# A change to a kernel

A Trainium2 kernel in raw Bass. Each change is traced through the code before it is run; then its result is given, and at the end why.

## The inputs

From the reference program:

~~~python
kernel_name = 'mk_adj_resnorm_d4_adj_r2_64a9f6'
~~~

The reference program's inputs, by name, type and shape:

~~~text
x: float32 [64, 128, 128]
adj: int32 [64, 128, 128]
nodemask: float32 [64, 128]
L0_gnn_W_fwd: float32 [128, 128]
L0_gnn_W_bwd: float32 [128, 128]
L0_gnn_W_loop: float32 [128, 128]
L0_gnn_Wg_fwd: float32 [128, 128]
L0_gnn_Wg_bwd: float32 [128, 128]
L0_gnn_Wg_loop: float32 [128, 128]
L0_gnn_b_fwd: float32 [39, 128]
L0_gnn_b_bwd: float32 [39, 128]
L0_gnn_b_loop: float32 [1, 128]
L0_gnn_bg_fwd: float32 [39, 128]
L0_gnn_bg_bwd: float32 [39, 128]
L0_gnn_bg_loop: float32 [1, 128]
L1_gnn_W: float32 [128, 128]
L1_gnn_a_1: float32 [128, 1]
L1_gnn_a_2: float32 [128, 1]
L1_gnn_a_12: float32 [128, 128]
L1_gnn_W_1: float32 [128, 128]
L1_gnn_W_2: float32 [128, 128]
L2_gnn_Wq: float32 [128, 128]
L2_gnn_bq: float32 [128]
L2_gnn_Wk: float32 [128, 128]
L2_gnn_bk: float32 [128]
L2_gnn_Wv: float32 [128, 128]
L2_gnn_bv: float32 [128]
L2_gnn_Wo: float32 [128, 128]
L2_gnn_bo: float32 [128]
L3_gnn_W: float32 [128, 128]
L3_gnn_a: float32 [32]
~~~

## The kernel

This version passes the check below. Parts that the changes do not touch are left out, as marked.

~~~python
from contextlib import ExitStack
import concourse.bass as bass
from concourse import mybir
F32 = mybir.dt.float32
BF16 = mybir.dt.bfloat16
I32 = mybir.dt.int32
ALU = mybir.AluOpType
ACT = mybir.ActivationFunctionType
AX = mybir.AxisListType
GRAPHS, N, D = 64, 128, 128
LAYERS = 4
G = 4
BATCHES = GRAPHS // G
W = G * D
HEADS = 8
HD = D // HEADS
HP = 32
# ... lines 18 to 23 left out
def need(eng, sem, value):
    if not isinstance(value, int) or value > 0:
        eng.wait_ge(sem, value)
def need_or(eng, sem, value, before, count):
    if isinstance(value, int) and value <= 0:
        eng.wait_ge(before, count)
    else:
        eng.wait_ge(sem, value)
# ... lines 32 to 34 left out
def real(b):
    return not isinstance(b, int) or 0 <= b < BATCHES
def every_batch(eng, body, before=False, after=0):
    for b in range(-1 if before else 0, BATCHES + after):
        body(b, b % 2, b // 2)
def later_layers(layer1, layer2, layer3):
# ... lines 41 to 44 left out
    for t in range(3):
        layer1(BATCHES + 1 + t)
# ... lines 47 to 54 left out
def build(nc, t, out):
    ctx = ExitStack()
    with ctx:
        def sb(name, shape, dt=F32):
            return ctx.enter_context(nc.sbuf_tensor(name, shape, dt))
        sems = {}
        def sem(name):
            if name not in sems:
                sems[name] = ctx.enter_context(nc.semaphore(name))
            return sems[name]
# ... lines 65 to 67 left out
        bank = [pair[i // 2][:, i % 2 * 512:i % 2 * 512 + 512] for i in range(8)]
        def cols(i, n=D):
            return slice(i * n, i * n + n)
        identf = sb("identf", [128, 128])
        identb = sb("identb", [128, 128], BF16)
        center = sb("center", [128, 128])
        headmask = sb("headmask", [128, HEADS])
        sel1 = sb("sel1", [128, HEADS * 128], BF16)
        sel2 = sb("sel2", [128, HEADS * 128], BF16)
        neghalf = sb("neghalf", [128, G])
        NAT = ["L0_gnn_W_loop", "L0_gnn_Wg_loop", "L1_gnn_W", "L1_gnn_a_12", "L2_gnn_Wq", "L2_gnn_Wk",
               "L2_gnn_Wv", "L2_gnn_Wo", "L3_gnn_W", "L0_gnn_W_fwd", "L0_gnn_Wg_fwd", "L0_gnn_W_bwd",
               "L0_gnn_Wg_bwd"]
        nat_all = sb("nat_all", [128, len(NAT) * 128])
        nat = {n: nat_all[:, cols(i)] for i, n in enumerate(NAT)}
        hg_w = {k: sb(f"hg_w_{k}", [128, 2 * D]) for k in ("loop", "fwd", "bwd")}
        hg_bias = sb("hg_bias", [128, 2 * D])
        bias_rest = sb("bias_rest", [128, 2 * D])
        bias_part = sb("bias_part", [128, 2 * D], BF16)
# ... lines 87 to 92 stand in the diff
        bk2 = sb("bk2", [128, 2])
        bvo = sb("bvo", [128, D])
        bo2 = sb("bo2", [128, D])
        bo_part = sb("bo_part", [128, D], BF16)
        bo3 = sb("bo3", [128, W], BF16)
        bo_row = sb("bo_row", [128, D])
        a3_row = sb("a3_row", [128, 2 * HD])
        w12 = sb("w12", [128, 2 * D])
        w12c = sb("w12c", [128, 2 * D])
        w1T = sb("w1T", [128, 128])
        a12T = sb("a12T", [128, 128])
        a12w = sb("a12w", [128, 128])
        bil = sb("bil", [128, 128])
        wa1 = sb("wa1", [128, 128])
        gT = {k: sb(f"gT_{k}", [128, 128]) for k in ("loop", "fwd", "bwd")}
        qT_w = sb("qT_w", [128, 128])
        kT_w = sb("kT_w", [128, 128])
        vT_w = sb("vT_w", [128, 128])
        oT_w = sb("oT_w", [128, 128])
# ... lines 112 to 114 left out
        X = sb("X", [128, GRAPHS * D])
        mask1 = sb("mask1", [128, GRAPHS * N], BF16)
        mask2 = sb("mask2", [128, GRAPHS * N], BF16)
        top = sb("top", [128, BATCHES])
        topmost = sb("topmost", [128, 1])
        toprow = sb("toprow", [1, 1])
        flag = sb("flag", [1, 1], I32)
        gx = sb("gx", [128, D])[:]
        xg = sb("xg", [128, D])
        xT = [sb(f"xT{s}", [128, W]) for s in range(2)]
# ... lines 125 to 138 left out
        elu = [sb(f"elu{s}", [128, W]) for s in range(2)]
# ... lines 140 to 144 left out
        y2x = [sb(f"y2x{s}", [128, G * (D + 1)]) for s in range(2)]
# ... lines 146 to 151 left out
        on = [arena[:, cols(14 + i, W)] for i in range(2)]
        onT = y2[0]
        t3 = kk
        vx = [sb(f"vx{s}", [128, G * HEADS * HP]) for s in range(2)]
# ... lines 156 to 161 left out
        def v3(ap, a):
            return ap.rearrange("p (a c) -> p a c", a=a)
        def x_of(b):
            return X[:, bass.ts(b, W)]
        def adj_of(b):
            return adj[:, bass.ts(b, W)]
        def heads_of(mask, b, g):
            return mask[:, bass.ts(G * b + g, N)].unsqueeze(1).broadcast_to([128, HQ, N])
# ... lines 170 to 181 left out
        def out_bank(b):
            return bank[6] if b < BATCHES - 2 else bank[4]
        prep = []
        def add(dst, lhsT, rhs=None, after=-1):
            prep.append((dst, lhsT, rhs, after))
            return len(prep) - 1
        add(hg_w["loop"][:, 0:D], nat["L0_gnn_W_loop"])
        p = add(gT["loop"][:], nat["L0_gnn_Wg_loop"])
# ... lines 190 to 222 stand in the diff
                    last = nc.tensor.matmul(o, lhsT, rhs, start=True, stop=True)
                last.then_inc(sem("prep_mm"), 1)
            pe.wait_ge(sem("prep"), steps[-1] + 1)
# ... lines 226 to 228 left out
        ghg, gvals = hg[0][:, 0:4 * D], vals[0][:, 0:2 * D]
        gbias = lk[0][:, 0:4 * D]
        gsum = arena[:, 0:GRAPHS * D]
# ... lines 232 to 240 stand in the diff
                eng.wait_ge(sem("G_again"), 16 * BATCHES)
        def general_steps(eng, step, bias=None):
            step(0, 0, True, 0)
            with eng.Fori(1, GRAPHS) as g:
                step(g, g, True, 0)
            with eng.Fori(0, RELS) as r:
                if bias:
# ... lines 248 to 254 stand in the diff
                    for i, n in enumerate(("b_fwd", "bg_fwd", "b_bwd", "bg_bwd")):
                        src = t[f"L0_gnn_{n}"][bass.ds(r, 1), :].rearrange("a d -> (a d)").partition_broadcast(128)
                        sp.dma_start(gbias[:, cols(i)], src).then_inc(sem("G_bias"), 16)
                def load(i, g, loop, r):
                    need(sp, sem("G_sum"), i)
                    sp.dma_start(gx, t["x"][bass.ds(g, 1)].rearrange("g n d -> (g n) d")).then_inc(sem("G_x"), 16)
                    sp.dma_start(ga, t["adj"][bass.ds(g, 1)].rearrange("g n d -> (g n) d")).then_inc(sem("G_adj"), 16)
                general_steps(sp, load, bias)
                def again(g):
                    sp.wait_ge(sem("G_sum"), STEPS)
                    need(sp, sem("G_y"), g)
                    sp.dma_start(gx, t["x"][bass.ds(g, 1)].rearrange("g n d -> (g n) d")).then_inc(sem("G_x"), 16)
                    sp.wait_ge(sem("G_norm"), g + 1)
                    sp.dma_start(X[:, bass.ts(g, D)], xg[:]).then_inc(sem("G_kept"), 16)
                again(0)
                with sp.Fori(1, GRAPHS) as g:
                    again(g)
# ... lines 272 to 284 stand in the diff
                dve.wait_ge(sem("G_rel"), 2)
                def bias(r):
                    dve.wait_ge(sem("G_onehot"), GRAPHS * (r + 1))
                    dve.wait_ge(sem("G_bias"), 64 * (r + 1))
                    nc.vector.tensor_scalar(rel[:], rel[:], 1.0, None, ALU.add).then_inc(sem("G_rel"), 1)
                def step(i, g, loop, r):
# ... lines 291 to 299 left out
                    if loop:
                        nc.vector.tensor_tensor(ghg[:, 0:2 * D], bank[2][:, 0:2 * D], hg_bias[:], ALU.add).then_inc(sem("G_hg"), 1)
# ... lines 302 to 305 left out
                    h = v3(ghg, 4)
                    nc.vector.tensor_tensor(v3(gvals, 2)[:, 0:n, :], h[:, 0:2 * n:2, :], h[:, 1:2 * n:2, :], ALU.mult)\
                      .then_inc(sem("G_vals"), 1)
                    dve.wait_ge(sem("G_z_mm"), i + 1)
                    total = gsum[:, bass.ts(g, D)]
# ... lines 311 to 314 left out
                general_steps(dve, step, bias)
                def norm(g):
# ... lines 317 to 319 left out
                    nc.vector.scalar_tensor_tensor(yb[0][:, 0:D], gsum[:, bass.ts(g, D)], 0.0, gx, ALU.max, ALU.add)\
# ... lines 321 to 325 left out
                    dve.drain()
                    nc.vector.tensor_scalar(gln[:, 0:1], gmv[:, 0:1], -1.0, None, ALU.mult)
                    nc.vector.tensor_scalar(gln[:, 1:2], gmv[:, 1:2], EPS, None, ALU.add).then_inc(sem("G_stats"), 1)
# ... lines 329 to 343 stand in the diff
                at = slice(32 * part, 32 * part + 1)
                dve.wait_ge(sem("bo_set"), 2 + 2 * part)
                nc.vector.tensor_copy(bo_part[:], bo2[:]).then_inc(sem("bo_set"), 1)
                dve.wait_ge(sem("bo_set"), 3 + 2 * part)
                nc.vector.tensor_copy(v3(bo3[at, :], G), bo_part[at, :].unsqueeze(1).broadcast_to([1, G, D]))
                nc.vector.tensor_tensor(bo2[:], bo2[:], bo_part[:], ALU.subtract).then_inc(sem("bo_set"), 1)
            for half in range(2):
                nc.vector.tensor_tensor(v3(a3_prod[:, cols(half)], HEADS), v3(nat["L3_gnn_W"], HEADS),
# ... lines 352 to 374 stand in the diff
                    pe.wait_ge(sem("G_adjf"), i + 1)
                    nc.tensor.transpose(bank[0][:, 0:128], gx, identf[:])
                    nc.tensor.transpose(bank[1][:, 0:128], gaf, identf[:]).then_inc(sem("G_T_mm"), 1)
                    pe.wait_ge(sem("G_onehot"), i + 1)
                    if loop:
                        mm(bank[2][:, 0:2 * D], gxT, hg_w["loop"][:], start=True, stop=True).then_inc(sem("G_hg_mm"), 1)
                    else:
                        mm(bank[2][:, 0:2 * D], gxT, hg_w["fwd"][:], start=True, stop=True)
                        mm(bank[2][:, 2 * D:4 * D], gxT, hg_w["bwd"][:], start=True, stop=True).then_inc(sem("G_hg_mm"), 1)
                    pe.wait_ge(sem("G_vals"), i + 1)
                    if loop:
                        mm(bank[3][:, 0:D], onehot[:, N:2 * N], gvals[:, 0:D], start=True, stop=True).then_inc(sem("G_z_mm"), 1)
                    else:
# ... lines 388 to 395 stand in the diff
                    pool.wait_ge(sem("G_stats"), g + 1)
                    nc.gpsimd.tensor_tensor(gln[:, 2:3], gln[:, 1:2], neghalf[:, 0:1], ALU.pow)
                    pool.drain()
                    nc.gpsimd.tensor_scalar(xg[:], yb[0][:, 0:D], gln[:, 0:1], gln[:, 2:3], ALU.add, ALU.mult)\
                      .then_inc(sem("G_norm"), 1)
# ... lines 401 to 407 stand in the diff
                sp.dma_start(v3(x_of(b), G), t["x"][bass.ts(b, G)].rearrange("g n d -> n g d"))\
# ... lines 409 to 415 stand in the diff
            sp.wait_ge(sem("stored"), 16 * BATCHES)
        def norm_pow(pool, L, b, s, turn):
            pool.wait_ge(sem(f"L{L}_stats_done"), b + 1)
            nc.gpsimd.tensor_tensor(ln[s][:, 2 * G:3 * G], ln[s][:, G:2 * G], neghalf[:], ALU.pow)
# ... lines 420 to 426 left out
        def norm_pool(pool, L, b, s, turn):
            norm_pow(pool, L, b, s, turn)
            norm_scale(L, b, s, range(G))
        def y_slot_free(dve, L, b):
            if L == 3:
                if b < 2:
                    dve.wait_ge(sem("L2_norm_done"), BATCHES - 1 + b)
                need(dve, sem("L3_norm_done"), b - 3)
            elif b < 2:
                if L > 0:
                    dve.wait_ge(sem(f"L{L - 1}_norm_done"), BATCHES - 1 + b)
# ... lines 438 to 443 left out
        def stats_done(dve, L, s):
# ... lines 445 to 448 left out
            m = v3(mv[s][:], G)
# ... lines 450 to 452 left out
        def stats_dve(dve, L, b, s):
            stats_nodes(dve, L, b, s, range(G))
# ... lines 455 to 468 stand in the diff
                nonlocal steps
                nc.gpsimd.affine_select(out=out_, in_=out_, compare_op=op, fill=fill, base=base,
                                        pattern=pattern, channel_multiplier=step).then_inc(sem("pool_set"), 1)
# ... lines 472 to 478 stand in the diff
                select(sel2[:].rearrange("p (h c) -> p h c", h=HEADS), [[-1, HEADS], [0, 128]], -32 * part)
                select(sel1[:].rearrange("p (h c) -> p h c", h=HEADS), [[-1, HEADS], [0, 128]], -32 * part - HEADS)
            select(center[:], [[0, 128]], 1 - D, fill=-1.0)
# ... lines 482 to 489 stand in the diff
                    norm_pow(pool, 1, b, b % 2, b // 2)
                b = t - 1
                if real(b):
                    p = v3(lk[b % 2], G)
                    pool.wait_ge(sem("L1_max"), b + 1)
                    nc.gpsimd.tensor_tensor(p, p, nm1[b % 2][:].unsqueeze(2).broadcast_to([128, G, N]), ALU.add)\
                      .then_inc(sem("L1_less_max"), 1)
                b = t - 3
                if real(b):
                    pool.wait_ge(sem("L1_elu"), b + 1)
                    nc.gpsimd.tensor_tensor(yb[b % 2][:], elu[b % 2][:], x_of(b), ALU.add)\
# ... lines 501 to 504 left out
            def layer2(t):
                if graph(t):
                    pool.wait_ge(sem("L2_max"), t + 1)
                    nc.gpsimd.tensor_tensor(v3(P2[t % 3], HEADS), v3(P2[t % 3], HEADS),
                                            nmx2[t % 2][:].unsqueeze(2).broadcast_to([128, HEADS, N]), ALU.add)\
# ... lines 510 to 516 left out
            def layer3(t):
                if graph(t - 1):
                    pool.wait_ge(sem("L3_max"), t)
                    p = P2[(t - 1) % 3]
                    nc.gpsimd.tensor_tensor(v3(p, HEADS), v3(p, HEADS),
                                            nmx2[(t - 1) % 2][:].unsqueeze(2).broadcast_to([128, HEADS, N]), ALU.add)\
# ... lines 523 to 534 left out
        @block.scalar
        def _(act):
            def row(ap, n):
# ... lines 538 to 564 stand in the diff
                        last = nc.scalar.activation(v3(hg[s][:, cols(i, 2 * D)], 2),
                                                    v3(bank[1 + 3 * s + i], 4)[:, 1:4:2, :], ACT.Sigmoid)
                    last.then_inc(sem("L0_gate"), 1)
                    if isinstance(b, int) and b < 4:
                        share = -(-len(loads) // 4)
                        for dst, src in loads[b * share:(b + 1) * share]:
                            act.dma_start(dst, src).then_inc(sem("params"), 16)
# ... lines 572 to 579 stand in the diff
                    act.wait_ge(sem("L1_u_mm"), b + 1)
                    need(act, sem("L1_logits_mm"), b - 1)
                    nc.scalar.activation(uT[b % 2], bank[1], ACT.Identity, bias=wa1[:, 0:1]).then_inc(sem("L1_uT"), 1)
# ... lines 583 to 589 left out
                if real(b):
                    act.wait_ge(sem("L1_z"), b + 1)
                    need(act, sem("L1_y_done"), b - 1)
                    nc.scalar.activation(elu[b % 2][:], z1[b % 2][:], ACT.Relu, bias=minus_one[:], scale=-1.0).then_inc(sem("L1_neg"), 1)
# ... lines 594 to 598 left out
                if real(t):
                    act.wait_ge(sem("L1_xT_mm"), t + 1)
                    need(act, sem("L1_xw_mm"), t - 1)
                    if t == 0:
                        act.wait_ge(sem("ones_row"), 2)
                    nc.scalar.copy(xT[t % 2][0:D - 1, :], bank[0][0:D - 1, :]).then_inc(sem("L1_xT"), 1)
                b = t - 2
                if real(b):
                    act.wait_ge(sem("L1_pT_mm"), b + 1)
                    need(act, sem("L1_z_mm"), b - 1)
                    nc.scalar.copy(pT1[b % 2], bank[4]).then_inc(sem("L1_pT"), 1)
                b = t - 3
                if real(b):
                    act.wait_ge(sem("L1_neg"), b + 1)
                    nc.scalar.activation(elu[b % 2][:], elu[b % 2][:], ACT.Exp, scale=-1.0).then_inc(sem("L1_elu_exp"), 1)
                b = t - 1
                if real(b):
# ... lines 616 to 619 left out
                    for i in range(2):
                        nc.scalar.copy(v3(y2x[s][:], G)[:, 2 * i:2 * i + 2, 0:D], v3(bank[3 + 2 * i], 2)[:, :, cols(1)])
                    for i in range(2):
                        last = nc.scalar.activation(v3(xw1[s][:, cols(i, 2 * D)], 2), v3(bank[3 + 2 * i], 2)[:, :, cols(0)],
                                                    ACT.Identity, bias=minus_one[:])
                    last.then_inc(sem("L1_xw"), 1)
            def layer2(t):
                b, j = t // G, t % G
                if j == 1 and real(b + 1):
                    act.wait_ge(sem("L2_xT_mm"), b + 2)
                    need(act, sem("L2_v_mm"), b)
                    nc.scalar.copy(xT[(b + 1) % 2][:], proj(t - 1)).then_inc(sem("L2_xT"), 1)
                if j == 1 and real(b):
                    act.wait_ge(sem("L2_v_mm"), b + 1)
                    need(act, sem("L2_pv_mm"), G * (b - 1))
                    nc.scalar.copy(vx[b % 2][:].rearrange("p (a c) -> p a c", c=HP)[:, :, 0:HD],
                                   v3(bank[7], G * HEADS)).then_inc(sem("L2_v"), 1)
                if j == 2 and real(b + 1):
                    act.wait_ge(sem("L2_k_mm"), b + 2)
                    need(act, sem("L2_s_mm"), G * b)
                    if b == -1:
                        act.wait_ge(sem("kmask_set"), 2)
                        act.wait_ge(sem("mask2_made"), BATCHES)
# ... lines 643 to 647 left out
                if j == 3 and real(b + 1):
                    act.wait_ge(sem("L2_q_mm"), b + 2)
                    need(act, sem("L2_s_mm"), G * b)
                    nc.scalar.activation(qT[(b + 1) % 2], first_q(b), ACT.Identity, bias=qk_bias[:, 2:3],
                                         scale=HD ** -0.5).then_inc(sem("L2_q"), 1)
                if graph(t - 3):
                    act.wait_ge(sem("L2_pv_mm"), t - 2)
                    need(act, sem("L2_out_mm"), t - 4)
                    nc.scalar.copy(oT[(t - 3) % 2][:], bank[6][:, 0:2 * N]).then_inc(sem("L2_oT"), 1)
# ... lines 657 to 660 left out
                if graph(t - 2):
                    act.wait_ge(sem("L2_pT_mm"), t - 1)
                    need(act, sem("L2_pv_mm"), t - 3)
                    nc.scalar.copy(pT2[t % 2], pair[2]).then_inc(sem("L2_pT"), 1)
            def layer3(t):
                g = t - 4
                if graph(g):
                    act.wait_ge(sem("L3_pT_mm"), g + 1)
                    need(act, sem("L3_pv_mm"), g - 1)
                    nc.scalar.copy(pT2[g % 2], pair[2]).then_inc(sem("L3_pT"), 1)
                b, k = (t + AHEAD - 1) // G, (t + AHEAD - 1) % G
                if real(b):
                    if k == 0:
                        act.wait_ge(sem("L3_xT_mm"), b + 1)
                        need(act, sem("L3_v_mm"), b - 1)
                        nc.scalar.copy(xT[b % 2][:], early(t - 1)).then_inc(sem("L3_xT"), 1)
                    if k == 2:
                        act.wait_ge(sem("L3_eT_mm"), b + 1)
                        need(act, sem("L3_s_mm"), G * (b - 1))
                        nc.scalar.copy(eT[b % 2][:], early(t - 1).bitcast(BF16)[:, 0:W]).then_inc(sem("L3_eT"), 1)
# ... lines 681 to 684 left out
                if graph(g):
                    act.wait_ge(sem("L3_pv_mm"), g + 1)
                    need(act, sem("L3_out_mm"), g - 1)
                    nc.scalar.copy(oT[g % 2][:], bank[7][:, 0:2 * N]).then_inc(sem("L3_oT"), 1)
                if k == 3 and real(b):
                    act.wait_ge(sem("L3_v_mm"), b + 1)
                    need(act, sem("L3_pv_mm"), G * (b - 1))
                    nc.scalar.copy(vx[b % 2][:].rearrange("p (a c) -> p a c", c=HP)[:, :, 0:HD],
                                   v3(early(t - 1), G * HEADS)).then_inc(sem("L3_v"), 1)
                if graph(t - 2):
                    act.wait_ge(sem("L3_less_max"), t - 1)
                    p = P2[(t - 2) % 3]
                    nc.scalar.activation(p, p, ACT.Exp).then_inc(sem("L3_exp"), 1)
# ... lines 698 to 727 stand in the diff
                                                       v3(hg[s][:, cols(i, 2 * D)], 2), ALU.mult)
                    last.then_inc(sem("L0_vals"), 1)
                if real(b - 1):
                    dve.wait_ge(sem("L0_z_mm"), b)
# ... lines 732 to 748 stand in the diff
                b = t - 4
                if real(b):
                    stats_dve(dve, 1, b, b % 2)
                b = t - 1
                if real(b):
# ... lines 754 to 758 left out
                    nc.vector.tensor_reduce(nm1[s][:], v3(lk[s], G), AX.X, ALU.max, negate=True).then_inc(sem("L1_max"), 1)
                b = t - 3
                if real(b):
                    s = b % 2
                    dve.wait_ge(sem("L1_elu_exp"), b + 1)
                    nc.vector.scalar_tensor_tensor(elu[s][:], z1[s][:], -1.0, elu[s][:], ALU.max, ALU.add)\
                      .then_inc(sem("L1_elu"), 1)
                b = t - 2
                if real(b):
                    s = b % 2
                    dve.wait_ge(sem("L1_z_mm"), b + 1)
                    nc.vector.reciprocal(rd1[s][:].rearrange("p (i g) -> p i g", i=2), v3(pair[3], 2)[:, :, D:2 * D + 2:D + 1])\
# ... lines 771 to 776 left out
            def layer2(t):
                b, j = t // G, t % G
                if graph(t):
# ... lines 780 to 783 left out
                    nc.vector.tensor_tensor(p, s, mask2[:, cols(t)].unsqueeze(1).unsqueeze(1).broadcast_to([128, 4, 2, N]), ALU.add)\
# ... lines 785 to 787 left out
                if graph(t):
                    dve.wait_ge(sem("L2_masked"), t + 1)
                    need(dve, sem("L2_less_max"), t - 1)
                    nc.vector.tensor_reduce(nmx2[t % 2][:], v3(P2[t % 3], HEADS), AX.X, ALU.max, negate=True)\
                      .then_inc(sem("L2_max"), 1)
                g = t - 4
                if graph(g):
                    o = bank[7][:, 0:2 * N].rearrange("p (h c) -> p h c", h=HEADS)
                    dve.wait_ge(sem("L2_out_mm"), g + 1)
                    nc.vector.reciprocal(rd3[g % 2][:], o[:, :, HD]).then_inc(sem("L2_rden"), 1)
# ... lines 798 to 814 left out
            def layer3(t):
                g = t - 5
                o = bank[7][:, 2 * N:4 * N].rearrange("p (h c) -> p h c", h=HEADS)
                if graph(g):
# ... lines 819 to 821 left out
                    nc.vector.reciprocal(rd3[g % 2][:], o[:, :, HD]).then_inc(sem("L3_rden"), 1)
                    dve.wait_ge(sem("L3_rden"), g + 1)
                    nc.vector.tensor_tensor(v3(y_of(3, g // G)[:, cols(g % G)], HEADS), o[:, :, 0:HD],
                                            rd3[g % 2][:].unsqueeze(2).broadcast_to([128, HEADS, HD]), ALU.mult)\
                      .then_inc(sem("L3_on"), 1)
                b, k = (t + AHEAD - 1) // G, (t + AHEAD - 1) % G
                if k == 1 and real(b):
                    e = v3(early(t - 1)[:, 0:G * 2 * HEADS], G)
                    dve.wait_ge(sem("L3_e_mm"), b + 1)
                    need(dve, sem("L3_eT_mm"), b)
                    for part in range(3):
                        at = v3(ep[:], G)[:, :, 32 * part:32 * part + 2 * HEADS]
                        need(dve, sem("L3_split"), 5 * b + 2 * part)
                        nc.vector.tensor_copy(at, e).then_inc(sem("L3_split"), 1)
                        if part < 2:
                            dve.wait_ge(sem("L3_split"), 5 * b + 2 * part + 1)
                            nc.vector.tensor_tensor(e, e, at, ALU.subtract).then_inc(sem("L3_split"), 1)
# ... lines 839 to 846 left out
                if graph(t - 1):
                    dve.wait_ge(sem("L3_leaky"), t)
                    need(dve, sem("L3_less_max"), t - 2)
                    nc.vector.tensor_reduce(nmx2[(t - 1) % 2][:], v3(p, HEADS), AX.X, ALU.max, negate=True)\
                      .then_inc(sem("L3_max"), 1)
                if j in (1, 2) and real(b - 2):
                    stats_nodes(dve, 3, b - 2, b % 2, (2 * j - 2, 2 * j - 1))
            later_layers(layer1, layer2, layer3)
        @block.tensor
# ... lines 856 to 862 stand in the diff
                    last = nc.tensor.transpose(dst[:, cols(i)], src[:, cols(i)], identf[:])
                return last
            def layer0(b, s, turn):
                if real(b):
                    pe.wait_ge(sem("L0_xT"), b + 1)
                    need(pe, sem("L0_vals"), b - 1)
                    if isinstance(b, int) and b == 0:
                        pe.wait_ge(sem("bias_split"), 6)
                    for i in range(2):
                        mm(bank[1 + 3 * s + i], ones[:], bias3[:], start=True, stop=False)
                        for g in range(2):
                            last = mm(bank[1 + 3 * s + i][:, cols(g, 2 * D)], xT[s][:, cols(2 * i + g)], hg_w["loop"][:],
                                      start=False, stop=g == 1)
                    last.then_inc(sem("L0_hg_mm"), 1)
                if real(b + 1):
# ... lines 878 to 894 stand in the diff
                    s = b % 2
                    pe.wait_ge(sem("L1_xT"), b + 1)
                    need(pe, sem("L1_uT"), b)
                    mm(bank[1], bil[:], xT[s][:], start=True, stop=True).then_inc(sem("L1_u_mm"), 1)
                    need(pe, sem("L1_leaky"), b)
                    mm(bank[2], identb[:], mask1[:, bass.ts(b, W)], start=True, stop=False)
                if real(t):
                    pe.wait_ge(sem("L0_norm_done"), t + 1)
                    need(pe, sem("L1_xT"), t)
                    transposes(bank[0], x_of(t), G).then_inc(sem("L1_xT_mm"), 1)
                if real(b):
                    pe.wait_ge(sem("L1_uT"), b + 1)
                    for g in range(G):
                        last = mm(bank[2][:, cols(g)], uT[s][:, cols(g)], xT[s][:, cols(g)], start=False, stop=g == G - 1)
# ... lines 909 to 915 left out
                if real(b):
                    need_or(pe, sem("L1_xw"), b, sem("L0_y_done"), BATCHES)
                    for g in range(G):
                        last = mm(bank[3 + 2 * (g // 2)][:, cols(g % 2, 2 * D)], xT[s][:, cols(g)], w12c[:], start=True, stop=True)
                    last.then_inc(sem("L1_xw_mm"), 1)
                b = t - 2
                if real(b):
# ... lines 923 to 925 left out
                    for g in range(G):
                        last = mm(z_of(g, D + 1), pT1[b % 2][:, cols(g)], y2x[b % 2][:, cols(g, D + 1)], start=True, stop=True)
                    last.then_inc(sem("L1_z_mm"), 1)
            def back(b):
                if b < BATCHES - 2:
# ... lines 931 to 936 left out
            def project_out(b):
                pe.wait_ge(sem("L2_onT"), b + 1)
                if b == 0:
                    pe.wait_ge(sem("bo_set"), 8)
# ... lines 941 to 944 left out
            def layer2(t):
# ... lines 946 to 961 left out
                if j == 2 and real(b + 1):
# ... lines 963 to 965 left out
                    mm(first_k(b), kT_w[:], xT[1 - s][:], start=True, stop=True).then_inc(sem("L2_k_mm"), 1)
                if j == 3 and real(b - 2) and b - 2 < BATCHES - 2:
                    back(b - 2)
                if j == 3 and real(b + 1):
                    pe.wait_ge(sem("L2_k"), b + 2)
                    if b < 0:
                        pe.wait_ge(sem("L1_xw"), BATCHES)
                    need(pe, sem("L2_on"), t - 4)
                    mm(first_q(b), qT_w[:], xT[1 - s][:], start=True, stop=True).then_inc(sem("L2_q_mm"), 1)
# ... lines 975 to 1008 left out
                if j == 0 and real(b + 1):
                    pe.wait_ge(sem("L1_norm_done"), b + 2)
                    if b == 0:
                        pe.wait_ge(sem("L1_z"), BATCHES)
# ... lines 1013 to 1024 left out
            def layer3(t):
# ... lines 1026 to 1051 left out
                if graph(t - 3):
                    pe.wait_ge(sem("L3_exp"), t - 2)
                    need_or(pe, sem("L3_pT"), t - 3, sem("L2_y_done"), BATCHES)
# ... lines 1055 to 1058 left out
                if real(b):
# ... lines 1060 to 1064 left out
                    if k == 1:
                        pe.wait_ge(sem("L3_xT"), b + 1)
                        if t == 0:
                            pe.wait_ge(sem("L2_y_done"), BATCHES - 1)
# ... lines 1069 to 1091 left out
    for name, value in inputs.items():
# ... lines 1093 to 1099 left out
~~~

## The check

Each version is built for the chip and then run in the instruction-level simulator with its race detector on. The run must end, and the outputs must be finite and agree with the reference within bounds. A version can fail by a data race, a semaphore race, a deadlock, NaN or inf, wrong values, a read of memory that it has not written, or a refusal by the build. The simulator fills memory that was never written with NaN and refuses most reads of bytes that still belong to an earlier tile. The race detector takes semaphore waits and drains, with what follows from them, as order. Queue order serves between TensorE's matmuls and transposes, except in the row-tile case below; on another engine it does not order a compute instruction's write after an earlier compute instruction's read, whatever the distance. It also counts as data races, when nothing orders them, two engines on one PSUM bank and 32-partition quadrant, reads included; two matmuls from different row tiles of one tiling mode into one bank and quadrant; and two Pool instructions in which different Q7 cores both read or both write the same 16 partitions, the cores being counted from each operand's start partition. A wait on an engine's compute instruction covers its earlier compute instructions. Most reads of SBUF or PSUM bytes last written under another tensor's name are refused, padding included.

## Change 1, to the kernel above

~~~diff
--- before.py
+++ after.py
@@ -87,6 +87,7 @@
         bias3 = sb("bias3", [128, 4 * D], BF16)
         ones = sb("ones", [128, 128], BF16)
         minus_one = sb("minus_one", [128, 1])
+        act_warm = sb("act_warm", [128, 1])
         a_cols = sb("a_cols", [128, 2])
         qk_bias = sb("qk_bias", [128, 4])
         evenodd = sb("evenodd", [128, 2])
@@ -190,33 +191,36 @@
         add(hg_w["loop"][:, D:2 * D], nat["L0_gnn_W_loop"], gT["loop"][:], p)
         first = len(prep)
         w1_at = add(w1T[:], nat["L1_gnn_W"], center[:])
+        a12_at = add(a12T[:], nat["L1_gnn_a_12"])
         for half in range(2):
             add(w12c[:, cols(half)], center[:], w12[:, cols(half)])
-        a12_at = add(a12T[:], nat["L1_gnn_a_12"])
+        a12w_at = add(a12w[:], a12T[:], w1T[:], a12_at)
+        oT_at = add(oT_w[:], nat["L2_gnn_Wo"])
+        add(qT_w[:], nat["L2_gnn_Wq"])
+        add(kT_w[:], nat["L2_gnn_Wk"])
+        add(bil[:, 0:D - 1], w1T[:], a12w[:, 0:D - 1], a12w_at)
+        add(bil[:, D - 1:D], w1T[:], a_cols[:, 1:2], w1_at)
+        add(vT_w[:], nat["L2_gnn_Wv"])
+        bvo_at = add(bvo[:], qk_bias[:, 3:4].broadcast_to([128, 128]), oT_w[:], oT_at)
+        add(wa1[:], w1T[:], a_cols[:, 0:1].broadcast_to([128, 128]), w1_at)
+        usual = len(prep)
         gT_at = {k: add(gT[k][:], nat[f"L0_gnn_Wg_{k}"]) for k in ("fwd", "bwd")}
         for k in ("fwd", "bwd"):
             add(hg_w[k][:, 0:D], nat[f"L0_gnn_W_{k}"])
-        a12w_at = add(a12w[:], a12T[:], w1T[:], a12_at)
-        add(qT_w[:], nat["L2_gnn_Wq"])
-        add(kT_w[:], nat["L2_gnn_Wk"])
-        add(vT_w[:], nat["L2_gnn_Wv"])
-        oT_at = add(oT_w[:], nat["L2_gnn_Wo"])
-        add(bil[:, 0:D - 1], w1T[:], a12w[:, 0:D - 1], a12w_at)
-        add(bil[:, D - 1:D], w1T[:], a_cols[:, 1:2], w1_at)
-        bvo_at = add(bvo[:], qk_bias[:, 3:4].broadcast_to([128, 128]), oT_w[:], oT_at)
-        add(wa1[:], w1T[:], a_cols[:, 0:1].broadcast_to([128, 128]), w1_at)
         for k in ("fwd", "bwd"):
             add(hg_w[k][:, D:2 * D], nat[f"L0_gnn_W_{k}"], gT[k][:], gT_at[k])
+        def prep_bank(i):
+            return bank[(1, 2, 6, 7)[i % 4]]
         def prep_copies(eng, copy, steps):
             for i in steps:
                 dst = prep[i][0]
                 eng.wait_ge(sem("prep_mm"), i + 1)
-                copy(dst, bank[4 + i % 4][:, 0:dst.shape[-1]]).then_inc(sem("prep"), 1)
+                copy(dst, prep_bank(i)[:, 0:dst.shape[-1]]).then_inc(sem("prep"), 1)
         def prep_pe(pe, steps):
             for i in steps:
                 dst, lhsT, rhs, after = prep[i]
                 need(pe, sem("prep"), max(after + 1, i - 3))
-                o = bank[4 + i % 4][:, 0:dst.shape[-1]]
+                o = prep_bank(i)[:, 0:dst.shape[-1]]
                 if rhs is None:
                     last = nc.tensor.transpose(o, lhsT, identf[:])
                 else:
@@ -232,9 +236,10 @@
         rel = sb("rel", [128, 1])
         gmv, gbn, gln = mv[0][:, 0:2], bn[0][:, 0:6], ln[0][:, 0:3]
         STEPS = GRAPHS * (RELS + 1)
-        def if_general(eng, body):
+        def read_flag(eng):
             eng.wait_ge(sem("flag_set"), 1)
-            value = eng.value_load(flag[0:1, 0:1], min_val=0, max_val=1)
+            return eng.value_load(flag[0:1, 0:1], min_val=0, max_val=1)
+        def if_general(eng, value, body):
             with eng.If(value > 0):
                 eng.wait_ge(sem("L0_norm_done"), BATCHES)
                 body(eng)
@@ -248,7 +253,7 @@
                     bias(r)
                 with eng.Fori(0, GRAPHS) as g:
                     step(GRAPHS * (r + 1) + g, g, False, r)
-        def general_sync(sp):
+        def general_sync(sp, value):
             def body(sp):
                 def bias(r):
                     sp.wait_ge(sem("G_hg"), GRAPHS * (r + 1))
@@ -272,13 +277,13 @@
                 sp.wait_ge(sem("G_kept"), 16 * GRAPHS)
                 for b in range(BATCHES):
                     sp.dma_start(v3(adj_of(b), G), t["adj"][bass.ts(b, G)].rearrange("g n m -> n g m")).then_inc(sem("G_again"), 16)
-            if_general(sp, body)
+            if_general(sp, value, body)
         def find_flag(dve):
             dve.wait_ge(sem("top_mm"), 1)
-            nc.vector.tensor_reduce(toprow[:], bank[7][0:1, 0:128], AX.X, ALU.max).then_inc(sem("top_set"), 1)
+            nc.vector.tensor_reduce(toprow[:], bank[0][0:1, 0:128], AX.X, ALU.max).then_inc(sem("top_set"), 1)
             dve.wait_ge(sem("top_set"), 2)
             nc.vector.tensor_scalar(flag[:], toprow[:], 1.0, None, ALU.is_ge).then_inc(sem("flag_set"), 1)
-        def general_dve(dve):
+        def general_dve(dve, value):
             def body(dve):
                 nc.vector.memset(rel[:], 1.0).then_inc(sem("G_rel"), 1)
                 nc.vector.memset(gvals, 0.0).then_inc(sem("G_rel"), 1)
@@ -329,15 +334,16 @@
                 norm(0)
                 with dve.Fori(1, GRAPHS) as g:
                     norm(g)
-            if_general(dve, body)
-        def l3_weights(dve):
+            if_general(dve, value, body)
+        def masks_of_heads(dve):
             dve.wait_ge(sem("params"), sems["n_params"])
             dve.wait_ge(sem("pool_ready"), 1)
             nc.vector.tensor_reduce(evenodd[:], headmask[:].rearrange("p (a b) -> p b a", b=2), AX.X, ALU.add)\
               .then_inc(sem("kmask_set"), 1)
-            nc.vector.memset(bo3[:], 0.0).then_inc(sem("bo_set"), 1)
             dve.wait_ge(sem("kmask_set"), 1)
             nc.vector.tensor_scalar(bk2[:], evenodd[:], qk_bias[:, 1:2], None, ALU.mult).then_inc(sem("kmask_set"), 1)
+        def late_weights(dve):
+            nc.vector.memset(bo3[:], 0.0).then_inc(sem("bo_set"), 1)
             dve.wait_ge(sem("prep"), bvo_at + 1)
             nc.vector.tensor_tensor(bo2[:], bvo[:], bo_row[:], ALU.add).then_inc(sem("bo_set"), 1)
             for part in range(3):
@@ -352,23 +358,23 @@
                                         a3_row[:, cols(half, HD)].unsqueeze(1).broadcast_to([128, HEADS, HD]), ALU.mult)\
                   .then_inc(sem("dve_set"), 1)
             nc.vector.tensor_copy(wh_w[:, 0:D], nat["L3_gnn_W"])
-            dve.wait_ge(sem("dve_set"), 3)
+            dve.wait_ge(sem("dve_set"), 5)
             nc.vector.tensor_reduce(a3_sum[:], v3(a3_prod[:], 2 * HEADS), AX.X, ALU.add).then_inc(sem("dve_set"), 1)
-            dve.wait_ge(sem("dve_set"), 4)
+            dve.wait_ge(sem("dve_set"), 6)
             nc.vector.tensor_copy(wh_w[:, D:D + HEADS], a3_sum[:, HEADS:2 * HEADS])
             nc.vector.tensor_copy(wh_w[:, D + HEADS:], a3_sum[:, 0:HEADS])
-        def general_act(act):
+        def general_act(act, value):
             def body(act):
+                prep_copies(act, nc.scalar.copy, range(usual, len(prep)))
                 def step(i, g, loop, r):
                     act.wait_ge(sem("G_hg"), i + 1)
                     gate = v3(ghg, 4)[:, 1:(2 if loop else 4):2, :]
                     nc.scalar.activation(gate, gate, ACT.Sigmoid).then_inc(sem("G_gate"), 1)
                 general_steps(act, step)
-            if_general(act, body)
-        def general_pe(pe):
-            pe.wait_ge(sem("top_set"), 1)
-            nc.tensor.transpose(bank[7][0:1, 0:128], topmost[:], identf[:]).then_inc(sem("top_mm"), 1)
+            if_general(act, value, body)
+        def general_pe(pe, value):
             def body(pe):
+                prep_pe(pe, range(usual, len(prep)))
                 def step(i, g, loop, r):
                     mm = nc.tensor.matmul
                     pe.wait_ge(sem("G_x"), 16 * (i + 1))
@@ -388,8 +394,8 @@
                         mm(bank[3][:, 0:D], onehot[:, 0:N], gvals[:, 0:D], start=True, stop=False)
                         mm(bank[3][:, 0:D], onehot[:, N:2 * N], gvals[:, D:2 * D], start=False, stop=True).then_inc(sem("G_z_mm"), 1)
                 general_steps(pe, step)
-            if_general(pe, body)
-        def general_pool(pool):
+            if_general(pe, value, body)
+        def general_pool(pool, value):
             def body(pool):
                 def norm(g):
                     need(pool, sem("G_kept"), 16 * g)
@@ -401,7 +407,7 @@
                 norm(0)
                 with pool.Fori(1, GRAPHS) as g:
                     norm(g)
-            if_general(pool, body)
+            if_general(pool, value, body)
         @block.sync
         def _(sp):
             for b in range(BATCHES):
@@ -409,7 +415,7 @@
                   .then_inc(sem(f"x_loaded{b}"), 16)
                 sp.dma_start(v3(adj_of(b), G), t["adj"][bass.ts(b, G)].rearrange("g n m -> n g m"))\
                   .then_inc(sem(f"adj_loaded{b}"), 16)
-            general_sync(sp)
+            general_sync(sp, read_flag(sp))
             for b in range(BATCHES):
                 sp.wait_ge(sem("L3_norm_done"), b + 1)
                 sp.dma_start(out[bass.ts(b, G)].rearrange("g n d -> n g d"), v3(x_of(b), G)).then_inc(sem("stored"), 16)
@@ -455,14 +461,9 @@
             stats_done(dve, L, s)
         @block.gpsimd
         def _(pool):
-            nc.gpsimd.memset(identf[:], 0.0)
-            nc.gpsimd.memset(ones[:], 1.0)
+            nc.gpsimd.memset(bias_rest[:], 0.0)
             nc.gpsimd.memset(minus_one[:], -1.0)
-            nc.gpsimd.memset(center[:], 0.0)
-            nc.gpsimd.memset(sel1[:], 0.0)
-            nc.gpsimd.memset(sel2[:], 0.0)
-            nc.gpsimd.memset(headmask[:], 1.0)
-            nc.gpsimd.memset(neghalf[:], -0.5).then_inc(sem("pool_set"), 1)
+            nc.gpsimd.memset(identf[:], 0.0).then_inc(sem("pool_set"), 1)
             steps = 1
             pool.wait_ge(sem("pool_set"), steps)
             def select(out_, pattern, base, op=ALU.not_equal, fill=1.0, step=1):
@@ -472,7 +473,17 @@
                 steps += 1
                 pool.wait_ge(sem("pool_set"), steps)
             select(identf[:], [[-1, 128]], 0)
+            nc.gpsimd.memset(ones[:], 1.0)
             nc.gpsimd.tensor_copy(identb[:], identf[:]).then_inc(sem("ident"), 1)
+            nc.gpsimd.memset(neghalf[:], -0.5)
+            for s in range(2):
+                nc.gpsimd.memset(v3(y2x[s][:], G)[:, :, D:D + 1], 1.0)
+            nc.gpsimd.memset(center[:], 0.0)
+            nc.gpsimd.memset(headmask[:], 1.0)
+            nc.gpsimd.memset(sel1[:], 0.0)
+            nc.gpsimd.memset(sel2[:], 0.0).then_inc(sem("pool_set"), 1)
+            steps += 1
+            pool.wait_ge(sem("pool_set"), steps)
             select(headmask[:], [[-HD, HEADS]], 0, ALU.is_ge, 0.0)
             select(headmask[:], [[HD, HEADS]], HD - 1, ALU.is_ge, 0.0, -1)
             for part in range(3):
@@ -482,8 +493,13 @@
             select(center[:], [[-1, 128]], 0)
             select(center[:], [[1, 128]], 2 - 2 * D, fill=0.0)
             nc.gpsimd.memset(ep[:], 0.0).then_inc(sem("pool_ready"), 1)
-            every_batch(pool, lambda b, s, turn: norm_pool(pool, 0, b, s, turn))
-            general_pool(pool)
+            def layer0(b, s, turn):
+                if b == BATCHES - 1:
+                    value.append(read_flag(pool))
+                norm_pool(pool, 0, b, s, turn)
+            value = []
+            every_batch(pool, layer0)
+            general_pool(pool, value[0])
             def layer1(t):
                 b = t - 4
                 if real(b):
@@ -538,27 +554,34 @@
                 return ap.rearrange("a n -> (a n)").partition_broadcast(128) if len(ap.shape) == 2 else ap.partition_broadcast(128)
             def col(ap):
                 return ap.rearrange("n a -> n a") if len(ap.shape) == 2 else ap.unsqueeze(1)
-            for dst, src in ((nat["L0_gnn_W_loop"], t["L0_gnn_W_loop"][:, :]), (nat["L0_gnn_Wg_loop"], t["L0_gnn_Wg_loop"][:, :]),
-                             (hg_bias[:, 0:D], row(t["L0_gnn_b_loop"], D)), (hg_bias[:, D:2 * D], row(t["L0_gnn_bg_loop"], D))):
-                act.dma_start(dst, src).then_inc(sem("L0_params"), 16)
+            act.dma_start(nat["L0_gnn_W_loop"], t["L0_gnn_W_loop"][:, :]).then_inc(sem("L0_params"), 16)
+            act.dma_start(nat["L0_gnn_Wg_loop"], t["L0_gnn_Wg_loop"][:, :]).then_inc(sem("L0_params"), 16)
+            act.wait_ge(sem("pool_set"), 1)
+            for part in range(3):
+                at = slice(32 * part, 32 * part + 1)
+                for half, n in enumerate(("b_loop", "bg_loop")):
+                    act.dma_start(bias_rest[at, cols(half)], t[f"L0_gnn_{n}"][:, :]).then_inc(sem("bias_loaded"), 16)
+            nc.scalar.activation(act_warm[:], minus_one[:], ACT.Sigmoid)
             loads = [(nat[n], t[n][:, :]) for n in NAT[2:]]
             loads += [(a_cols[:, 0:1], col(t["L1_gnn_a_1"])), (a_cols[:, 1:2], col(t["L1_gnn_a_2"])),
                       (w12[:, 0:D], t["L1_gnn_W_1"][:, :]), (w12[:, D:2 * D], t["L1_gnn_W_2"][:, :]),
                       (qk_bias[:, 0:1], col(t["L2_gnn_bq"])), (qk_bias[:, 1:2], col(t["L2_gnn_bk"])),
                       (qk_bias[:, 3:4], col(t["L2_gnn_bv"])), (bo_row[:], row(t["L2_gnn_bo"], D)),
-                      (a3_row[:], row(t["L3_gnn_a"], 2 * HD))]
+                      (a3_row[:], row(t["L3_gnn_a"], 2 * HD)),
+                      (hg_bias[:, 0:D], row(t["L0_gnn_b_loop"], D)), (hg_bias[:, D:2 * D], row(t["L0_gnn_bg_loop"], D))]
             sems["n_params"] = 16 * len(loads)
-            act.wait_ge(sem("pool_set"), 1)
+            prep_copies(act, nc.scalar.copy, range(first))
             def layer0(b, s, turn):
+                if real(b):
+                    act.wait_ge(sem(f"adj_loaded{b}"), 16)
+                    need(act, sem("L0_top"), b - 1)
+                    nc.scalar.activation(elu[s][:], adj_of(b), ACT.Relu, bias=minus_one[:],
+                                         accum_out=top[:, bass.ds(b, 1)]).then_inc(sem("L0_top"), 1)
                 if real(b + 1):
                     act.wait_ge(sem("L0_xT_mm"), b + 2)
                     need(act, sem("L0_hg_mm"), b)
                     nc.scalar.copy(xT[1 - s][:], bank[0]).then_inc(sem("L0_xT"), 1)
                 if real(b):
-                    act.wait_ge(sem(f"adj_loaded{b}"), 16)
-                    need(act, sem("L0_top"), b - 1)
-                    nc.scalar.activation(elu[s][:], adj_of(b), ACT.Relu, bias=minus_one[:],
-                                         accum_out=top[:, bass.ds(b, 1)]).then_inc(sem("L0_top"), 1)
                     act.wait_ge(sem("L0_hg_mm"), b + 1)
                     need(act, sem("L0_vals"), b - 1)
                     for i in range(2):
@@ -572,8 +595,8 @@
             every_batch(act, layer0, before=True)
             act.wait_ge(sem("params"), 16 * len(loads))
             nc.scalar.mul(qk_bias[:, 2:3], qk_bias[:, 0:1], HD ** -0.5).then_inc(sem("bq_scaled"), 1)
-            prep_copies(act, nc.scalar.copy, range(first, len(prep)))
-            general_act(act)
+            prep_copies(act, nc.scalar.copy, range(first, usual))
+            general_act(act, read_flag(act))
             def layer1(t):
                 b = t - 1
                 if real(b):
@@ -698,30 +721,33 @@
             later_layers(layer1, layer2, layer3)
         @block.vector
         def _(dve):
-            for s in range(2):
-                nc.vector.memset(vx[s][:], 0.0)
             nc.vector.memset(bias3[:], 0.0).then_inc(sem("dve_set"), 1)
             dve.wait_ge(sem("dve_set"), 1)
+            dve.wait_ge(sem("bias_loaded"), 96)
+            for part in range(3):
+                row = slice(32 * part, 32 * part + 1)
+                nc.vector.tensor_copy(bias_part[:], bias_rest[:]).then_inc(sem("bias_split"), 1)
+                dve.wait_ge(sem("bias_split"), 2 * part + 1)
+                last = nc.vector.tensor_copy(v3(bias3[row, :], 2), bias_part[row, :].unsqueeze(1).broadcast_to([1, 2, 2 * D]))
+                if part < 2:
+                    last = nc.vector.tensor_tensor(bias_rest[:], bias_rest[:], bias_part[:], ALU.subtract)
+                last.then_inc(sem("bias_split"), 1)
+                if part < 2:
+                    dve.wait_ge(sem("bias_split"), 2 * part + 2)
+            for s in range(2):
+                nc.vector.memset(vx[s][:], 0.0).then_inc(sem("dve_set"), 1)
+            dve.wait_ge(sem("dve_set"), 3)
             for s in range(2):
                 nc.vector.memset(vx[s][:].rearrange("p (a c) -> p a c", c=HP)[:, :, HD:HD + 1], 1.0)
-            prep_copies(dve, nc.vector.tensor_copy, range(first))
-            dve.wait_ge(sem("L0_params"), 64)
-            rest = hg_bias
-            for part in range(3):
-                row = slice(32 * part, 32 * part + 1)
-                nc.vector.tensor_copy(bias_part[:], rest[:]).then_inc(sem("bias_split"), 1)
-                dve.wait_ge(sem("bias_split"), 2 * part + 1)
-                for i in range(2):
-                    nc.vector.tensor_copy(bias3[row, cols(i, 2 * D)], bias_part[row, :])
-                nc.vector.tensor_tensor(bias_rest[:], rest[:], bias_part[:], ALU.subtract).then_inc(sem("bias_split"), 1)
-                dve.wait_ge(sem("bias_split"), 2 * part + 2)
-                rest = bias_rest
             def layer0(b, s, turn):
                 if real(b):
                     dve.wait_ge(sem(f"adj_loaded{b}"), 16)
                     need(dve, sem("L0_z_mm"), b - 1)
                     nc.vector.tensor_scalar(loopm[s][:], adj_of(b), 1.0, None, ALU.is_equal)
                     nc.vector.tensor_scalar(mask1[:, bass.ts(b, W)], adj_of(b), 0.0, MASKED, ALU.is_le, ALU.mult)
+                    if b == BATCHES - 1:
+                        dve.wait_ge(sem("L0_top"), BATCHES)
+                        nc.vector.tensor_reduce(topmost[:], top[:], AX.X, ALU.max).then_inc(sem("top_set"), 1)
                     dve.wait_ge(sem("L0_gate"), b + 1)
                     for i in range(2):
                         last = nc.vector.tensor_tensor(v3(vals[s][:, cols(i, 2 * D)], 2), v3(bank[1 + 3 * s + i], 4)[:, 0:4:2, :],
@@ -732,17 +758,19 @@
                     y_slot_free(dve, 0, b - 1)
                     nc.vector.scalar_tensor_tensor(yb[1 - s][:], bank[3], 0.0, x_of(b - 1), ALU.max, ALU.add)\
                       .then_inc(sem("L0_y_done"), 1)
+                    if b == BATCHES - 1:
+                        find_flag(dve)
                     stats_dve(dve, 0, b - 1, 1 - s)
+                if b == BATCHES - 1:
+                    dve.wait_ge(sem("L0_hg_mm"), BATCHES)
+                    for i in range(2):
+                        nc.vector.memset(xT[i][96:128, :], 1.0).then_inc(sem("ones_row"), 1)
             every_batch(dve, layer0, after=1)
-            for s in range(2):
-                nc.vector.memset(v3(y2x[s][:], G)[:, :, D:D + 1], 1.0)
-                nc.vector.memset(xT[s][96:128, :], 1.0).then_inc(sem("ones_row"), 1)
-            dve.wait_ge(sem("L0_top"), BATCHES)
-            nc.vector.tensor_reduce(topmost[:], top[:], AX.X, ALU.max).then_inc(sem("top_set"), 1)
-            find_flag(dve)
-            l3_weights(dve)
-            general_dve(dve)
+            general_dve(dve, read_flag(dve))
+            masks_of_heads(dve)
             def layer1(t):
+                if t == BATCHES + 2:
+                    late_weights(dve)
                 if real(t):
                     nc.vector.tensor_scalar(mask2[:, bass.ts(t, W)], adj_of(t), 0.0, MASKED, ALU.is_equal, ALU.mult)\
                       .then_inc(sem("mask2_made"), 1)
@@ -856,7 +884,7 @@
         def _(pe):
             mm = nc.tensor.matmul
             pe.wait_ge(sem("ident"), 1)
-            pe.wait_ge(sem("L0_params"), 64)
+            pe.wait_ge(sem("L0_params"), 32)
             prep_pe(pe, range(first))
             def transposes(dst, src, n):
                 for i in range(n):
@@ -878,17 +906,22 @@
                     pe.wait_ge(sem(f"x_loaded{b + 1}"), 16)
                     need(pe, sem("L0_xT"), b + 1)
                     transposes(bank[0], x_of(b + 1), G).then_inc(sem("L0_xT_mm"), 1)
+                if b == BATCHES:
+                    pe.wait_ge(sem("top_set"), 1)
+                    nc.tensor.transpose(bank[0][0:1, 0:128], topmost[:], identf[:]).then_inc(sem("top_mm"), 1)
+                    pe.wait_ge(sem("params"), sems["n_params"])
+                    pe.wait_ge(sem("pool_ready"), 1)
+                    prep_pe(pe, range(first, usual))
+                    value.append(read_flag(pe))
                 if real(b - 1):
                     pe.wait_ge(sem("L0_vals"), b)
                     need(pe, sem("L0_y_done"), b - 1)
                     for g in range(G):
                         last = mm(bank[3][:, cols(g)], loopm[1 - s][:, cols(g)], vals[1 - s][:, cols(g)], start=True, stop=True)
                     last.then_inc(sem("L0_z_mm"), 1)
+            value = []
             every_batch(pe, layer0, before=True, after=1)
-            pe.wait_ge(sem("params"), sems["n_params"])
-            pe.wait_ge(sem("pool_ready"), 1)
-            prep_pe(pe, range(first, len(prep)))
-            general_pe(pe)
+            general_pe(pe, value[0])
             def layer1(t):
                 b = t - 1
                 if real(b):
~~~

### Trace

1. Hunks in order.
- `act_warm`, a new [128,1] tile.
- The prep list is reordered. `usual` splits off the fwd/bwd entries, and the banks become `(1, 2, 6, 7)[i % 4]`.
- `read_flag` is split from `if_general`, and every general function takes `value`.
- `find_flag` and the top transpose move from bank 7 to bank 0.
- `l3_weights` becomes `masks_of_heads` and `late_weights`; `dve_set` waits go 3/4 to 5/6.
- `general_act` and `general_pe` run prep from `usual` on.
- Pool: memset order, `bias_rest` zeroing, y2x ones column, early flag read.
- ACT: bias rows by DMA (`bias_loaded`), warm-up, first prep copies, top before the xT copy, 22 loads.
- DVE: bias split on `bias_rest`, topmost/flag/ones rows inside layer 0, `late_weights` in layer1 at t = 18.
- PE: `L0_params` 32; top transpose, prep and flag read at b = 16.

2. Prep indices. 0..2 are the loop weights, so first = 3. Then w1T 3, a12T 4, w12c 5 and 6, a12w 7, oT 8, q 9, k 10, bil 11 and 12, vT 13, bvo 14, wa1 15, so usual = 16. a12w needs `prep` >= max(5, 4), which covers w1T and a12T. bil at 11 needs 8, the copy of a12w. bvo at 14 needs 11, covering oT at 8. wa1 at 15 needs 12. Bank reuse: entry i waits for i-3 copies, that is, the copy of i-4, which used the same bank. All `prep` increments now come from ACT.

3. Do prep banks 1 and 2 collide with layer 0? Entries 0..2 use banks 1, 2, 6, and `pe.wait_ge(sem("prep"), steps[-1] + 1)` stands before the bias matmul into bank 1. At b = 16 entry 3 takes bank 7 and entry 4 bank 1. Bank 1 was last used by batch 14 (s = 0). PE has waited `top_set` >= 1, incremented by DVE in its b = 15 pass, after the batch 14 vals reads; those had waited on `L0_gate` 15, so ACT's gate reads are done too. Batch 15 lives in banks 4 and 5 and z in bank 3, neither touched by prep. Banks 6 and 7 are idle in layer 0. Layer 1's bank 1, 2 and 6/7 writes follow the wait for `prep` 16. Closed.

4. Bank 0 for the top transpose. ACT's last read of it is the xT copy of batch 15; PE waited `L0_xT` >= 16 in its b = 15 pass. DVE's reduce of bank 0 precedes `flag_set`, which PE waits for in `read_flag(pe)` before any layer 1 transpose. The shapes are [128,1] to [1,128], at PSUM partition 0.

5. Can the end of layer 0 deadlock? DVE at b = 15: masks, `L0_top` 16, `top_set` 1, `L0_gate` 16, vals 16, `L0_z_mm` 15, y of batch 14, then `top_mm` 1. ACT at b = 15 issues top first, then waits `L0_hg_mm` 16. PE at b = 15 gives hg 16 and z 15 (needs vals 15 and y_done 14), and at b = 16 needs only `top_set` 1 for `top_mm`. DVE then gives `top_set` 2 and `flag_set`. PE's prep needs `params`, `pool_ready` and ACT's copies; ACT leaves its loop after hg 16 and vals 15. PE reads the flag, waits vals 16, and gives z 16, which DVE wants at b = 16. Pool needs `L0_stats_done` 15 for batch 14, then `flag_set` at b = 15; DVE's path to `flag_set` needs no norm of batch 14. No cycle.

6. xT ones rows. PE reads all of xT in batches 14 and 15. DVE waits `L0_hg_mm` 16 before `memset(xT[i][96:128, :], 1.0)`, which orders both the PE reads and the ACT writes before them. ACT's layer 1 copy over rows 96..126 waits `ones_row` 2. Closed.

7. Bias split. Pool zeroes `bias_rest` before the identf memset carrying `pool_set` 1, and ACT waits for that before its DMAs. Six DMAs give 96, awaited in full, which fits the Trainium skill's rule in DMA: Bandwidth & Descriptors that only the full count shows landing. Rows 0, 32, 64 hold the bias. Part 0 copies row 0 of its bf16; the subtraction leaves the first residual in row 32 and then the second in row 64. Increments: 1, 2, 3, 4, 5, 6, the last on the part 2 bias3 copy; PE waits 6. Between parts, waits 2 and 4 order the bias3 read of `bias_part` before its rewrite. The unused rows of bias3 stay zero, so `ones` sums three parts as before. Shapes [1,2,2D] agree. `[:, :]` on `b_loop` needs a 2-D input; `row` accepts either rank and the declaration is left out, so this remains a small build risk.

8. Pool setup. `select(identf)` waits `pool_set` 1 and gives 2. sel2's memset gives 3, and `steps` is 3 before the next wait, so headmask, sel1, sel2 and center are settled before their selects. `ones` precedes the `ident` increment PE waits for. The y2x ones column precedes `pool_ready`, awaited by PE at b = 16; ACT writes only columns 0:D of y2x. `minus_one` precedes `pool_set` 1, awaited by ACT before the warm-up. neghalf precedes wait 3 on Pool itself. All start at partition 0, so cores keep their own partitions.

9. ACT order. The top activation writes `elu[s]`; two batches back is covered by `L0_top` >= b-1. Later layer 1 writes to elu wait `L1_z` from DVE, itself past `L0_top` 16. Loads: 11 + 9 + 2 = 22, share 6, 24 >= 22, so all are issued in b = 0..3. `act_warm` is written once and read by nothing.

10. `dve_set`: bias3 1, vx 2 and 3, products 4 and 5, reduce 6. The waits 3, 5 and 6 fit. Is `late_weights` too late? `bo_set` goes memset 1, bo2 2, then two per part to 8, and `project_out(0)` waits for 8. `prep` 15 is already met. It runs at t = 18, reached through `layer1(BATCHES + 1 + t)` with t = 1. bk2 is made earlier, before ACT's `kmask_set` 2. The wh_w reader is left out, but PE's printed `L2_onT` wait in `project_out(0)`, ahead of layer 3, follows these DVE copies. The declaration of `a3_prod` is also left out; whether it shares memory cannot be read here.

11. General path, if taken. `hg_bias` now comes with `params`; DVE adds it only after PE's matmul, and PE waited for `params` at b = 16. Entries 16..21 have needs 13, 14, 15, 16, 17, 18 and both sides run them inside the same branch. PE enters after `L0_norm_done` 16, so the banks are free. If not taken, no printed wait asks for `prep` above 16.

12. Forecast. No fault follows from the printed lines. The riskiest new access is prep entry 4 writing bank 1 while layer 0 is still finishing; `pe.wait_ge(sem("top_set"), 1)` closes it. What remains is in the left-out declarations: the rank of `b_loop` and the memory of `a3_prod`. The version is expected to pass.

Verdict before the run: it passes the check (chance of passing: 86 in 100).

### Result

The version passed the check. It also gave the right result on a Trainium2 chip.

## Why change 1 passed

A near version failed with a data race:

~~~text
RaceCondition: Serialization hazard (Pool instruction with Q7 core 6 writing SBUF partitions 96-111 then Pool instruction with Q7 core 0 writing SBUF partitions 96-111): the earlier instruction is Pool instruction #105 and engine Pool is only synchronized with Pool instructions through #101 when the current instruction issues; two Q7 cores both reading, or both writing, the same 16 SBUF partitions at the same time can corrupt data and hang the Pool engine (seen on trn2 hardware). Make the Pool engine wait for the earlier instruction's completion before it issues the current one.
Earlier instruction:
[cut]
~~~

From that version to this one:

~~~diff
--- before.py
+++ after.py
@@ -496,7 +496,4 @@
             def layer0(b, s, turn):
                 if b == BATCHES - 1:
-                    pool.wait_ge(sem("L0_hg_mm"), BATCHES)
-                    for i in range(2):
-                        nc.gpsimd.memset(xT[i][96:128, :], 1.0).then_inc(sem("ones_row"), 1)
                     value.append(read_flag(pool))
                 norm_pool(pool, 0, b, s, turn)
@@ -765,4 +762,8 @@
                         find_flag(dve)
                     stats_dve(dve, 0, b - 1, 1 - s)
+                if b == BATCHES - 1:
+                    dve.wait_ge(sem("L0_hg_mm"), BATCHES)
+                    for i in range(2):
+                        nc.vector.memset(xT[i][96:128, :], 1.0).then_inc(sem("ones_row"), 1)
             every_batch(dve, layer0, after=1)
             general_dve(dve, read_flag(dve))
~~~

The deciding rule comes from the check text and the message: two Pool instructions must not let different Q7 cores write the same 16 partitions unless the Pool engine has waited for the earlier one. Cores are counted from each operand's start partition.

The easiest place to break this was the ones rows. The near version had Pool issue `nc.gpsimd.memset(xT[i][96:128, :], 1.0)` after only `pool.wait_ge(sem("L0_hg_mm"), BATCHES)`. That operand starts at 96, so core 0 writes partitions 96-111. An earlier Pool write of all 128 partitions reaches them through core 6. The `L0_hg_mm` wait is on TensorE; the message says Pool was synchronized only through #101, while the earlier instruction is #105. The message is cut, so #105 is likely part of the preceding batch's `norm_pool`.

This version issues `nc.vector.memset(xT[i][96:128, :], 1.0)` instead. No Q7 core writes those rows, and the printed Pool memsets and selects start at partition 0. The rows are ordered too: `dve.wait_ge(sem("L0_hg_mm"), BATCHES)` follows TensorE's last layer 0 reads of `xT`, which follow ACT's copies, and ACT's first layer 1 copy waits for `ones_row` 2. This version ran correctly on the chip; the near version there: not run.

The trace in hindsight. The forecast was right. Step 6 decided the `xT` rows: it puts both memsets on DVE after `L0_hg_mm` 16 and before `ones_row` 2. Step 8 adds that the Pool setup operands start at partition 0. Step 12 ranked prep entry 4 in bank 1 as riskiest and did not mention the choice of engine for the 96:128 rows, where the near version failed.

Step 5 has one false number: it lets ACT leave its loop after vals 15, but `need(act, sem("L0_vals"), b - 1)` at b = 15 asks only for 14. The wait is weaker than stated, so the finding of no cycle stands.

The pass settles step 7's doubt on the rank of `b_loop`, and in the check the doubt on `a3_prod` in step 10. Resting on left-out lines: step 5 on `y_slot_free`, step 9 on who increments `L1_z`, step 10 on who increments `L2_onT`.

To carry over. When a write to a slice that starts above partition 0 could go to Pool, count its Q7 cores from that start partition, and check that Pool has waited for its own earlier writes to those partitions, since a wait on another engine's semaphore may not cover them.
